# A change to a kernel

A Trainium2 kernel in Tile for eight cores. Each change is traced through the code before it is run; then its result is given, and at the end why.

## The inputs

From the reference program:

~~~python
kernel_name = 'mk_seq_postln_d1_jaxref_r8_bb4353'
~~~

The reference program's inputs, by name, type and shape, before any split over the cores:

~~~text
L0_attn_x: bfloat16 [2, 1024, 256]
L0_attn_Wq: bfloat16 [256, 2048]
L0_attn_Wk: bfloat16 [256, 512]
L0_attn_Wv: bfloat16 [256, 512]
L0_attn_Wo: bfloat16 [2048, 256]
L0_attn_head_scale: bfloat16 [1, 16, 1, 1]
L0_ffn_gamma: bfloat16 [256]
L0_ffn_beta: bfloat16 [256]
L0_ffn_mu: bfloat16 [256, 16, 128]
L0_ffn_scale: bfloat16 [1]
L0_ffn_W1: bfloat16 [16, 256, 64]
L0_ffn_b1: bfloat16 [16, 64]
L0_ffn_W2: bfloat16 [16, 64, 256]
L0_ffn_b2: bfloat16 [16, 256]
~~~

## The kernel

This version passes the check below.

~~~python
import contextlib
import math
import ml_dtypes
import numpy as np
from concourse import bass, mybir
from concourse.kernels.custom_comms.operand import DstId, remote_transfer
from concourse.libnrt import (
    TRN2_NUM_CORES_PER_NODE,
    PhysicalAddress,
    get_dma_mask_from_physical,
    logical_to_physical_core_id,
)
BF = mybir.dt.bfloat16
F32 = mybir.dt.float32
I32 = mybir.dt.int32
AF = mybir.ActivationFunctionType
ALU = mybir.AluOpType
AX = mybir.AxisListType
NODE = TRN2_NUM_CORES_PER_NODE
ARMS = 4 * NODE
LN_EPS = 1e-5
L2_EPS = 1e-12
GROUPS = [list(range(8))]
HEADS = ("core_b", "hbm")
def input_shard_spec():
    return {
        "L0_attn_x": ("core_a", None, None),
        "L0_attn_Wq": (None, HEADS),
        "L0_attn_Wk": (None, HEADS),
        "L0_attn_Wv": (None, HEADS),
        "L0_attn_Wo": (HEADS, None),
        "L0_attn_head_scale": (None, HEADS, None, None),
        "L0_ffn_mu": (None, HEADS, None),
        "L0_ffn_W1": (HEADS, None, None),
        "L0_ffn_b1": (HEADS, None),
        "L0_ffn_W2": (HEADS, None, None),
        "L0_ffn_b2": (HEADS, None),
    }
def _phys(node_parity):
    return [logical_to_physical_core_id(l, node_parity, trn_type="TRN2") for l in range(NODE)]
def _engines(src, dst, taken, count):
    free = get_dma_mask_from_physical(src, dst) & ~taken
    mine = [e for e in range(16) if free >> e & 1][:count]
    assert len(mine) == count
    return sum(1 << e for e in mine)
def group_send(tc, cc, sem, src_of, dst_of, own=None, local=None):
    for arm in tc.SwitchCoreId([mybir.EngineType.Pool], n=ARMS):
        phys = _phys(arm.node_id_4 & 1)
        lg = arm.logical % NODE
        me, taken, transfers = lg % 4, 0, []
        for r in range(4):
            if r == me:
                continue
            pd = phys[lg - me + r]
            mask = _engines(phys[lg], pd, taken, 4)
            taken |= mask
            pa = PhysicalAddress.from_phys(pd)
            transfers.append(
                remote_transfer(
                    dst_ids=[DstId(rid=pa.rid, pnc=pa.pnc)],
                    dma_engine_mask=mask,
                    remote_sem=sem.sem,
                    src=src_of(r),
                    dst=dst_of((me - r) % 4),
                )
            )
        cc.remote_dma_fused(transfers, local_sem=local)
        if own is not None:
            own(me)
GOT = 12
SAFE_SCORE = 60.0
SAFE_LOGIT = 40.0
def root_send(tc, cc, sem, src, dst_of, acquire, local=None):
    for arm in tc.SwitchCoreId([mybir.EngineType.Pool], n=ARMS):
        phys = _phys(arm.node_id_4 & 1)
        lg = arm.logical % NODE
        me = lg % 8
        pd = phys[lg - me]
        pa = PhysicalAddress.from_phys(pd)
        cc.remote_dma_fused(
            [
                remote_transfer(
                    dst_ids=[DstId(rid=pa.rid, pnc=pa.pnc)],
                    dma_engine_mask=_engines(phys[lg], pd, 0, 8),
                    remote_sem=sem.sem,
                    src=src,
                    dst=dst_of(me),
                )
            ],
            local_sem=local,
        )
        if me == 0:
            cc.wait_inc(sem, 64, acquire=[acquire])
def kernel(tc, ins, outs):
    nc = tc.nc
    N, D, DH, H = 1024, 256, 128, 4
    SCALE = 1.0 / math.sqrt(DH)
    x = ins["L0_attn_x"][:, :, :].flatten_outer_dims()
    out = outs[0][:, :, :].flatten_outer_dims()
    half = DH // 2
    inv_freq = 1.0 / 10000.0 ** (np.arange(0, DH, 2, dtype=np.float64) / DH)
    ang = np.arange(N, dtype=np.float64)[None, :] * inv_freq[:, None]
    ang = np.concatenate([ang[:, :512], ang[:, 512:]], axis=0)
    cs_np = np.stack([np.cos(ang), np.sin(ang)], axis=1)
    cs_d = nc.inline_tensor(cs_np.astype(ml_dtypes.bfloat16), name="rope_cs")
    with contextlib.ExitStack() as es:
        es.enter_context(
            tc.manual_schedule(
                engines={
                    mybir.EngineType.PE,
                    mybir.EngineType.Activation,
                    mybir.EngineType.DVE,
                    mybir.EngineType.Pool,
                    mybir.EngineType.SP,
                }
            )
        )
        cst = es.enter_context(tc.sbuf_pool(name="cst", bufs=1))
        wk = es.enter_context(tc.sbuf_pool(name="wk", bufs=2))
        big = es.enter_context(tc.psum_pool(name="big", bufs=2))
        sm = es.enter_context(tc.psum_pool(name="sm", bufs=4))
        V, A, G, PE = nc.vector, nc.scalar, nc.gpsimd, nc.tensor
        def mm(o, l, r, start=True, stop=True):
            PE.matmul(o, l, r, start=start, stop=stop)
        rsv = [cst.tile([128, 3, D], BF, name=f"rsv{c}") for c in range(2)]
        rso0 = [cst.tile([128, D], BF, name=f"own{c}") for c in range(2)]
        rxl = [cst.tile([128, 3, 257], F32, name=f"rxl{c}") for c in range(2)]
        rmu = cst.tile([128, 3, 2, 512], BF, name="rmu")
        rso = [cst.tile([128, 3, 2, D], BF, name=f"rso{q}") for q in range(2)]
        fin = cst.tile([128, 8, 2, D // 2], F32, name="fin")
        xs = cst.tile([128, 8, D], BF, name="xs")
        wq = cst.tile([128, 2, 512], BF, name="wq")
        wkk = cst.tile([128, 2, DH], BF, name="wkk")
        wv = cst.tile([128, 2, DH], BF, name="wv")
        csk = cst.tile([128, 2, 512], BF, name="csk")
        mus = cst.tile([128, 2, 512], BF, name="mus")
        xo = cst.tile([128, 2, D], BF, name="xo")
        wo = cst.tile([128, H, D], BF, name="wo")
        hs = cst.tile([128, H], BF, name="hs")
        gam = cst.tile([128, D], BF, name="gam")
        bet = cst.tile([128, D], BF, name="bet")
        scl = cst.tile([128, 1], BF, name="scl")
        w1 = cst.tile([128, 2, 4, 64], BF, name="w1")
        w2 = cst.tile([128, 2, D], BF, name="w2")
        b1 = cst.tile([128, 2], BF, name="b1")
        b2 = cst.tile([1, 4, D], BF, name="b2")
        xv = x.rearrange("(t p) d -> p t d", p=128)
        ld = nc.sync.dma_start
        ld(out=xs[:, 0:4, :], in_=xv[:, 0:4, :])
        A.dma_start(out=wkk[:], in_=ins["L0_attn_Wk"][:, :].rearrange("(k p) m -> p k m", p=128))
        ld(out=xs[:, 4:8, :], in_=xv[:, 4:8, :])
        A.dma_start(out=csk[:], in_=cs_d[:, :, :])
        A.dma_start(out=wq[:], in_=ins["L0_attn_Wq"][:, :].rearrange("(k p) m -> p k m", p=128))
        ld(out=wv[:], in_=ins["L0_attn_Wv"][:, :].rearrange("(k p) m -> p k m", p=128))
        ld(out=mus[:], in_=ins["L0_ffn_mu"][:, :, :].rearrange("(k p) e s -> p k (e s)", p=128))
        ld(out=scl[:], in_=ins["L0_ffn_scale"][:].partition_broadcast(128))
        ld(out=hs[:], in_=ins["L0_attn_head_scale"][:, :, :, :].rearrange("a h b c -> (a b c h)").partition_broadcast(128))
        ld(out=wo[:], in_=ins["L0_attn_Wo"][:, :].rearrange("(h p) m -> p h m", p=128))
        rank4 = nc.sync.partition_id() % 4
        for c in range(2):
            ld(out=xo[:, c, :], in_=x[bass.ds(rank4 * 128 + c * 512, 128), :])
        ld(out=gam[:], in_=ins["L0_ffn_gamma"][:].partition_broadcast(128))
        ld(out=bet[:], in_=ins["L0_ffn_beta"][:].partition_broadcast(128))
        for k in range(2):
            ld(out=w1[:, k], in_=ins["L0_ffn_W1"][:, k * 128 : (k + 1) * 128, :].rearrange("e p h -> p e h"))
        for q in range(2):
            ld(out=w2[:, q, :], in_=ins["L0_ffn_W2"][2 * q : 2 * q + 2, :, :].rearrange("e h d -> (e h) d"))
            ld(out=b1[:, q : q + 1], in_=ins["L0_ffn_b1"][2 * q : 2 * q + 2, :].rearrange("e h -> (e h)").unsqueeze(1))
        ld(out=b2[:], in_=ins["L0_ffn_b2"][:, :].unsqueeze(0))
        ones = cst.tile([128, 256], BF, name="ones")
        V.memset(ones[:], 1.0)
        idt = cst.tile([128, 128], BF, name="idt")
        G.affine_select(idt[:], ones[:, 0:128], pattern=[[1, 128]], base=0, channel_multiplier=-1, compare_op=ALU.is_equal, fill=0.0)
        onesf = cst.tile([128, 128], F32, name="onesf")
        V.memset(onesf[:], 1.0)
        idf = cst.tile([128, 128], F32, name="idf")
        G.affine_select(idf[:], onesf[:], pattern=[[1, 128]], base=0, channel_multiplier=-1, compare_op=ALU.is_equal, fill=0.0)
        mh = cst.tile([128, 8], F32, name="mh")
        V.memset(mh[:], -0.5)
        lnc = cst.tile([128, 2, 2], F32, name="lnc")
        V.memset(lnc[:, 0, 0:1], 1.0 + LN_EPS)
        V.memset(lnc[:, 0, 1:2], 1.0)
        V.memset(lnc[:, 1, 0:1], LN_EPS * LN_EPS)
        V.memset(lnc[:, 1, 1:2], LN_EPS)
        v = cst.tile([128, 8, 129], BF, name="v")
        V.memset(v[:, :, 128:129], 1.0)
        G.memset(fin[:], 0.0)
        oslow = cst.tile([128, H, N // 2], F32, name="oslow")
        G.memset(oslow[:], 0.0)
        oslow = oslow[:].rearrange("p h n -> p (h n)").bitcast(BF).rearrange("p (h n) -> p h n", h=H)
        blk2 = cst.tile([128, 2], BF, name="blk2")
        V.memset(blk2[:], 0.0)
        V.memset(blk2[0:64, 0:1], 1.0)
        V.memset(blk2[64:128, 1:2], 1.0)
        P = {(c, p): cst.tile([128, 4 * c + 4, 2, 512], BF, name=f"P{c}{p}") for c in range(2) for p in range(2)}
        slow_l = P[0, 0][:].rearrange("p j a i -> p (j a i)").bitcast(F32)
        slow_p = P[0, 1][:, 0:2].rearrange("p j a i -> p (j a i)")
        slow_t = P[0, 1][:, 2].rearrange("p a (n t) -> p (a n) t", t=128)
        slow_s = cst.tile([128, 4], F32, name="slow_s")
        finb = fin[:].rearrange("p r c d -> p (r c d)").bitcast(BF).rearrange("p (r c d) -> p r c d", r=8, c=2)
        cc = es.enter_context(
            tc.collective(
                replica_groups=GROUPS,
                shared_outs=[*[t[:] for t in rsv], *[t[:] for t in rxl], rmu[:], *[t[:] for t in rso], fin[:]],
                sems=12,
            )
        )
        S_RS, S_XL, S_MU, S_SO, S_FIN = (0, 1), (2, 3), 4, (5, 8), (6, 7)
        S_LOC = (9, 10, 11)
        def warm(ps, n):
            for _ in range(n):
                mm(ps[:, 0:256], ones[:, 0:128], ones[:])
        xT = cst.tile([128, 2, N], BF, name="xT")
        wp = sm.tile([128, 512], F32, name="wp", tag="m")
        warm(wp, 13)
        for q in range(4):
            pt = sm.tile([128, 2, 256], BF, name="pt", tag="m")
            for t in range(2):
                for k in range(2):
                    PE.transpose(pt[:, k, t * 128 : (t + 1) * 128], xs[:, 2 * q + t, k * 128 : (k + 1) * 128], idt[:])
            dst = xT[:, :, q * 256 : (q + 1) * 256]
            if q % 2:
                A.activation(dst, pt[:], AF.Copy)
            else:
                V.tensor_copy(dst, pt[:])
        csq = [cst.tile([128, 2, 512], BF, name=f"csq{c}") for c in range(2)]
        for hh in range(2):
            V.tensor_copy(csq[0][64 * hh : 64 * hh + 64], csk[0:64])
        wqd = cst.tile([128, 2, 2, 2, 2, 64], BF, name="wqd")
        for k in range(2):
            src = wq[:, k].rearrange("p (q a z d) -> p q a z d", q=2, a=2, z=2)
            for z in range(2):
                V.tensor_copy(wqd[:, k, 0, z], src[:, 0, :, z, :])
        for hh in range(2):
            G.tensor_copy(csq[1][64 * hh : 64 * hh + 64], csk[64:128])
        for k in range(2):
            src = wq[:, k].rearrange("p (q a z d) -> p q a z d", q=2, a=2, z=2)
            for z in range(2):
                G.tensor_copy(wqd[:, k, 1, z], src[:, 1, :, z, :])
        qrt = cst.tile([128, 2, 2, N], BF, name="qr")
        qr = [qrt[:, p] for p in range(2)]
        kc = cst.tile([128, 2, 512], BF, name="kc")
        kd = cst.tile([128, 2, 512], BF, name="kd")
        def q_proj(p, c, wide=False, defer=False):
            e = wk.tile([128, 2, 512], BF, name="e", bufs=4)
            if wide:
                ps = big.tile([128, 2, 512], F32, name="ps", tag="b")
                pss = [ps[:, z, :] for z in range(2)]
            else:
                pss = [sm.tile([128, 512], F32, name="pq", tag="m")[:] for z in range(2)]
            for z in range(2):
                for k in range(2):
                    mm(pss[z], wqd[:, k, p, z].rearrange("p a d -> p (a d)"), xT[:, k, c * 512 : c * 512 + 512], start=k == 0, stop=k == 1)
                if not wide and not (defer and z):
                    A.activation(e[:, z, :], pss[z], AF.Copy)
            if wide:
                A.activation(e[:], ps[:], AF.Copy)
            return (e, pss) if defer else e
        class Rope:
            def __init__(self, p, c, e):
                self.e, self.cs, self.dst = e, csq[c], qr[p][:, :, c * 512 : c * 512 + 512]
                self.t = wk.tile([128, 2, 512], BF, name="t")
                self.u = wk.tile([128, 2, 512], BF, name="u")
            def mul(self, pool=False):
                e, cs = self.e, self.cs
                V.tensor_tensor(out=self.t[:], in0=e[:], in1=cs[:, 0, :].unsqueeze(1).to_broadcast([128, 2, 512]), op=ALU.mult)
                if pool:
                    for z in (1, 0):
                        G.tensor_tensor(out=self.u[:, z], in0=e[:, z], in1=cs[:, 1, :], op=ALU.mult)
                else:
                    V.tensor_tensor(out=self.u[:], in0=e[:], in1=cs[:, 1, :].unsqueeze(1).to_broadcast([128, 2, 512]), op=ALU.mult)
                return self
            def add(self):
                V.tensor_tensor(out=self.dst[:, 0], in0=self.t[:, 0, :], in1=self.u[:, 1, :], op=ALU.subtract)
                V.tensor_tensor(out=self.dst[:, 1], in0=self.t[:, 1, :], in1=self.u[:, 0, :], op=ALU.add)
        def q_rope(p, c, e):
            Rope(p, c, e).mul().add()
        def v_proj(q):
            pv = sm.tile([128, 4, 128], F32, name="pv", tag="m")
            for t in range(4):
                for k in range(2):
                    j = 4 * q + t
                    mm(pv[:, t, :], xT[:, k, j * 128 : (j + 1) * 128], wv[:, k, :], start=k == 0, stop=k == 1)
            A.activation(v[:, 4 * q : 4 * q + 4, 0:128], pv[:], AF.Copy)
        psk = big.tile([128, 2, 512], F32, name="ps", tag="b")
        for z in range(2):
            for k in range(2):
                for c in range(2):
                    mm(psk[64 * c : 64 * c + 64, z, :], wkk[:, k, z * 64 : z * 64 + 64], xT[:, k, c * 512 : c * 512 + 512], start=k == 0, stop=k == 1)
        ke = wk.tile([128, 2, 512], BF, name="ke", bufs=1)
        kt = wk.tile([128, 2, 512], BF, name="t")
        ku = wk.tile([128, 2, 512], BF, name="u")
        for z in range(2):
            A.activation(ke[:, z], psk[:, z], AF.Copy)
            V.tensor_tensor(out=kt[:, z], in0=ke[:, z], in1=csk[:, 0, :], op=ALU.mult)
            V.tensor_tensor(out=ku[:, z], in0=ke[:, z], in1=csk[:, 1, :], op=ALU.mult)
        e00 = q_proj(0, 0, wide=True)
        e01 = q_proj(0, 1)
        v_proj(0)
        e11 = q_proj(1, 1)
        v_proj(1)
        e10, pss10 = q_proj(1, 0, defer=True)
        V.tensor_tensor(out=kc[:, 0], in0=kt[:, 0], in1=ku[:, 1], op=ALU.subtract)
        V.tensor_tensor(out=kc[:, 1], in0=kt[:, 1], in1=ku[:, 0], op=ALU.add)
        V.tensor_copy(kd[64:128], kc[0:64])
        Rope(0, 0, e00).mul(pool=True).add()
        sqs = {}
        def square(name, e, eng):
            sqs[name] = P[1, 1][:, len(sqs)]
            eng.tensor_tensor(out=sqs[name], in0=e[:], in1=e[:], op=ALU.mult)
        oT = cst.tile([128, H, N], BF, name="oT")
        prt = [cst.tile([128, 4, D], BF, name=f"prt{c}") for c in range(2)]
        def scores(c, p, j):
            off = max(0, j * 128 - c * 512)
            ps = big.tile([128, 2, 512], F32, name="ps", tag="b")
            jc, jj = j // 4, (j % 4) * 128
            for z in range(2):
                for a in range(2):
                    r = slice(64 * a, 64 * a + 64)
                    kt = kc if a == jc else kd
                    mm(ps[:, a, off:512], kt[r, z, jj : jj + 128], qr[p][r, z, c * 512 + off : c * 512 + 512], start=z == 0, stop=z == 1)
            A.activation(P[c, p][:, j, :, off:512], ps[:, :, off:512], AF.Exp, scale=SCALE)
            if j >= 4 * c:
                blk = P[c, p][:, j, :, off : off + 128]
                G.affine_select(blk, blk, pattern=[[0, 2], [1, 128]], base=0, channel_multiplier=-1, compare_op=ALU.is_ge, fill=0.0)
        class Av:
            def __init__(self, c, p, ib):
                self.c, self.p, self.ib = c, p, ib
                self.po = sm.tile([128, 2, 129], F32, name="po", tag="m")
            def half(self, a):
                c, ib = self.c, self.ib
                last = 4 * c + ib
                for j in range(last + 1):
                    mm(self.po[:, a, :], P[c, self.p][:, j, a, ib * 128 : (ib + 1) * 128], v[:, j, :], start=j == 0, stop=j == last)
                return self
            def norm(self, act=False):
                rz = wk.tile([128, 2], F32, name="rz")
                V.reciprocal(rz[:].unsqueeze(2), self.po[:, :, 128:129])
                on = wk.tile([128, 2, 128], BF, name="on", bufs=8)
                if act:
                    for a in range(2):
                        A.activation(on[:, a, :], self.po[:, a, 0:128], AF.Copy, scale=rz[:, a : a + 1])
                    return on
                V.tensor_tensor(out=on[:], in0=self.po[:, :, 0:128], in1=rz[:].unsqueeze(2).to_broadcast([128, 2, 128]), op=ALU.mult)
                return on
        def av_mm(c, p, ib):
            return Av(c, p, ib).half(0).half(1)
        def av(c, p, ib, act=False):
            return av_mm(c, p, ib).norm(act)
        def otr(c, p, i2, ons):
            pt = sm.tile([128, 2, 256], BF, name="pt", tag="m")
            for ii in range(2):
                for a in range(2):
                    PE.transpose(pt[:, a, ii * 128 : (ii + 1) * 128], ons[ii][:, a, :], idt[:])
            n0 = c * 512 + i2 * 256
            dst = oT[:, 2 * p : 2 * p + 2, n0 : n0 + 256]
            V.tensor_tensor(out=dst, in0=pt[:], in1=oslow[:, 2 * p : 2 * p + 2, n0 : n0 + 256], op=ALU.add)
        def wo_mm(c, i2):
            pw = sm.tile([128, 2, D], F32, name="pw", tag="m")
            order = [(ii, h) for hp in range(2) for ii in range(2) for h in (2 * hp, 2 * hp + 1)]
            for n, (ii, h) in enumerate(order):
                n0 = c * 512 + (2 * i2 + ii) * 128
                mm(pw[:, ii, :], oT[:, h, n0 : n0 + 128], wos[:, h, :], start=n == 0, stop=n == 7)
            return pw
        def send_rs(c):
            group_send(
                tc,
                cc,
                cc.sems[S_RS[c]],
                lambda r: prt[c][:, r, :],
                lambda k: rsv[c][:, k - 1, :],
                own=lambda me: G.tensor_copy(rso0[c][:], prt[c][:, me, :]),
                local=cc.sems[S_LOC[1]] if c == 0 else None,
            )
            cc.wait_inc(cc.sems[S_RS[c]], GOT, acquire=[rsv[c][:]])
        y = cst.tile([128, 2, D], F32, name="y")
        xnT = cst.tile([128, 2, 2, 128], BF, name="xnT")
        snd = [cst.tile([128, 257], F32, name=f"snd{c}") for c in range(2)]
        class Norm:
            def __init__(self, c):
                self.c = c
                self.sb = snd[c][:].bitcast(BF)
                self.xl = self.sb[:, 0:256]
                self.rn = snd[c][:, 256:257]
            def alloc(self):
                self.z = sm.tile([128, D], F32, name="z", tag="m")
            def stats(self):
                c, z = self.c, self.z
                mm(z[:], idt[:], xo[:, c, :], stop=False)
                mm(z[:], idt[:], rso0[c][:], start=False, stop=False)
                for r in range(3):
                    mm(z[:], idt[:], rsv[c][:, r, :], start=False, stop=r == 2)
                st = wk.tile([128, 6], F32, name="st")
                self.mv = mv = wk.tile([128, 2], F32, name="mv")
                V.bn_stats(st[:], z[:])
                V.bn_aggr(mv[:], st[:])
                vv = wk.tile([128, 2], F32, name="vv")
                self.rr = rr = wk.tile([128, 2], F32, name="rr")
                V.scalar_tensor_tensor(out=vv[:], in0=lnc[:, 0], scalar=mv[:, 1:2], in1=lnc[:, 1], op0=ALU.mult, op1=ALU.add)
                G.tensor_tensor(out=rr[:], in0=vv[:], in1=mh[:, 0:2], op=ALU.pow)
                self.tg = wk.tile([128, D], F32, name="tg")
                V.scalar_tensor_tensor(out=self.tg[:], in0=z[:], scalar=mv[:, 0:1], in1=gam[:], op0=ALU.subtract, op1=ALU.mult)
            def rows(self):
                V.scalar_tensor_tensor(out=self.xl, in0=self.tg[:], scalar=self.rr[:, 0:1], in1=bet[:], op0=ALU.mult, op1=ALU.add)
                sq = wk.tile([128, D], BF, name="sq")
                ss = wk.tile([128, 1], F32, name="ss")
                V.scalar_tensor_tensor(out=sq[:], in0=self.xl, scalar=1.0, in1=self.xl, op0=ALU.mult, op1=ALU.mult, accum_out=ss[:])
                V.tensor_scalar(out=ss[:], in0=ss[:], scalar1=L2_EPS * L2_EPS, scalar2=None, op0=ALU.max)
                G.tensor_tensor(out=self.rn, in0=ss[:], in1=mh[:, 0:1], op=ALU.pow)
            def flip(self):
                pt = sm.tile([128, 2, 128], BF, name="pt", tag="m")
                for k in range(2):
                    PE.transpose(pt[:, k, :], self.sb[:, k * 128 : (k + 1) * 128], idt[:])
                V.tensor_copy(self.sb[:, 256:512], pt[:].rearrange("p k n -> p (k n)"))
            def send(self):
                c = self.c
                group_send(tc, cc, cc.sems[S_XL[c]], lambda r: snd[c][:], lambda k: rxl[c][:, k - 1, :])
                cc.wait_inc(cc.sems[S_XL[c]], GOT, acquire=[rxl[c][:]])
            def rest(self):
                V.tensor_scalar(out=y[:, self.c, :], in0=self.z[:], scalar1=self.mv[:, 0:1], scalar2=self.rr[:, 1:2], op0=ALU.subtract, op1=ALU.mult)
                self.xn = wk.tile([128, D], BF, name="xn")
                V.tensor_scalar(out=self.xn[:], in0=self.xl, scalar1=self.rn, scalar2=None, op0=ALU.mult)
            def flip_xn(self):
                pt = sm.tile([128, 2, 128], BF, name="pt", tag="m")
                for k in range(2):
                    PE.transpose(pt[:, k, :], self.xn[:, k * 128 : (k + 1) * 128], idt[:])
                V.tensor_copy(xnT[:, :, self.c, :], pt[:])
        ET = cst.tile([128, 16, 2, 128], BF, name="ET")
        zn = cst.tile([128, 2], F32, name="zn")
        def combine_logits(c, s):
            pl = sm.tile([128, 4, 128], F32, name="pl", tag="m")
            for e in range(4):
                for k in range(2):
                    mm(pl[:, e, :], (rmu[:, s - 1] if s else mun[:])[:, k, e * 128 : (e + 1) * 128], xnT[:, k, c, :], start=k == 0, stop=k == 1)
            A.activation(ET[:, 4 * s : 4 * s + 4, c, :], pl[:], AF.Exp)
        def combine_norm(c):
            pz = sm.tile([128, 1], F32, name="pz", tag="m")
            for s in range(16):
                mm(pz[:], ET[:, s, c, :], ones[:, 0:1], start=s == 0, stop=s == 15)
            V.reciprocal(zn[:, c : c + 1], pz[:])
        mun = cst.tile([128, 2, 512], BF, name="mun")
        wos = cst.tile([128, H, D], BF, name="wos")
        msq = wk.tile([128, 2, 512], BF, name="msq", bufs=1)
        rs = wk.tile([128, 4], F32, name="rs")
        rsh = wk.tile([128, 2, 4], BF, name="rsh")
        r01 = Rope(0, 1, e01).mul(pool=True)
        V.tensor_copy(e10[:, 1, :], pss10[1])
        r01.add()
        for j in range(4):
            scores(0, 0, j)
        G.tensor_copy(kd[0:64], kc[64:128])
        square("e11", e11, G)
        square("k", ke, V)
        square("e00", e00, V)
        square("e01", e01, V)
        scores(1, 0, 0)
        scores(1, 0, 1)
        ons0 = [av(0, 0, 0), av(0, 0, 1)]
        q_rope(1, 1, e11)
        scores(1, 0, 2)
        ons0.append(av(0, 0, 2))
        square("e10", e10, V)
        scores(1, 0, 3)
        ons0.append(av(0, 0, 3))
        otr(0, 0, 0, ons0[0:2])
        pq = sm.tile([128, 5, 4, 2], F32, name="pq", tag="m")
        def row_sums(n, name):
            for b in range(4):
                for z in range(2):
                    mm(pq[:, n, b, :], sqs[name][:, z, b * 128 : (b + 1) * 128], blk2[:], start=z == 0, stop=z == 1)
        for n, name in enumerate(("k", "e00", "e01")):
            row_sums(n, name)
        scores(1, 0, 4)
        otr(0, 0, 1, ons0[2:4])
        row_sums(3, "e11")
        row_sums(4, "e10")
        mxs = cst.tile([128, 2], F32, name="mxs")
        pqf = pq[:].rearrange("p n b a -> p (n b a)")
        V.tensor_reduce(out=mxs[:, 0:1], in_=pqf[:, 0:8], axis=AX.X, op=ALU.max)
        V.tensor_reduce(out=mxs[:, 1:2], in_=pqf[:, 8:40], axis=AX.X, op=ALU.max)
        mxr = cst.tile([1, 2], F32, name="mxr")
        G.tensor_reduce(out=mxr[:], in_=mxs[:], axis=AX.C, op=ALU.max)
        bnd = cst.tile([1, 2], F32, name="bnd")
        V.tensor_tensor(out=bnd[:, 0:1], in0=mxr[:, 0:1], in1=mxr[:, 1:2], op=ALU.mult)
        V.tensor_tensor(out=bnd[:, 1:2], in0=scl[0:1], in1=scl[0:1], op=ALU.mult)
        safe = cst.tile([1, 2], I32, name="safe")
        V.tensor_scalar(out=safe[:, 0:1], in0=bnd[:, 0:1], scalar1=(SAFE_SCORE / SCALE) ** 2, scalar2=None, op0=ALU.is_le)
        V.tensor_scalar(out=safe[:, 1:2], in0=bnd[:, 1:2], scalar1=SAFE_LOGIT**2, scalar2=None, op0=ALU.is_le)
        V.tensor_tensor(out=msq[:], in0=mus[:], in1=mus[:], op=ALU.mult)
        scores(1, 0, 5)
        scores(1, 0, 6)
        ons = [av(1, 0, 0)]
        scores(1, 0, 7)
        scores(1, 1, 0)
        ons.append(av(1, 0, 1))
        pn = sm.tile([128, 4], F32, name="pn", tag="m")
        for s in range(4):
            for k in range(2):
                mm(pn[:, s : s + 1], msq[:, k, s * 128 : (s + 1) * 128], ones[:, 0:1], start=k == 0, stop=k == 1)
        nrm = wk.tile([128, 4], F32, name="nrm")
        V.tensor_scalar(out=nrm[:], in0=pn[:], scalar1=L2_EPS * L2_EPS, scalar2=None, op0=ALU.max)
        G.tensor_tensor(out=rs[:], in0=nrm[:], in1=mh[:, 0:4], op=ALU.pow)
        scores(1, 1, 1)
        scores(1, 1, 2)
        engines = [mybir.EngineType.PE, mybir.EngineType.Activation, mybir.EngineType.DVE, mybir.EngineType.Pool, mybir.EngineType.SP]
        def load_flag(n):
            return nc.values_load(safe[0:1, n : n + 1], engines=engines, min_val=0, max_val=1, skip_runtime_bounds_check_because="a comparison gives 0 or 1")
        safe_scores = load_flag(0)
        def shifted_exp(dst, src, z_out):
            nm = slow_s[:, 0:1]
            V.tensor_reduce(out=nm, in_=src, axis=AX.X, op=ALU.max)
            V.tensor_scalar(out=nm, in0=nm, scalar1=-1.0, scalar2=None, op0=ALU.mult)
            A.activation(dst, src, AF.Exp, bias=nm, accum_out=z_out)
        with tc.If(safe_scores < 1):
            q_rope(1, 0, e10)
            mask = P[1, 0][:, 0:2].rearrange("p j a i -> p (j a i)")[:, 0:1920]
            V.memset(mask, 0.0)
            G.affine_select(mask, mask, pattern=[[-1, 1920]], base=896, channel_multiplier=1, compare_op=ALU.is_ge, fill=-3.0e38)
            qb = P[0, 1][:, 3].rearrange("p a i -> p (a i)")[:, 0:512].rearrange("p (q z t) -> p q z t", q=2, z=2)
            with tc.For_i(0, N, 128) as i0:
                V.tensor_copy(qb, qrt[:, :, :, bass.ds(i0, 128)])
                for h in range(H):
                    p, a = divmod(h, 2)
                    r = slice(64 * a, 64 * a + 64)
                    ps = big.tile([128, 2, 512], F32, name="ps", tag="b")
                    for jc in range(2):
                        for z in range(2):
                            mm(ps[:, jc, :], qb[r, p, z, :], (kc if a == jc else kd)[r, z, :], start=z == 0, stop=z == 1)
                    L = slow_l[:, 0:N]
                    V.scalar_tensor_tensor(out=L, in0=ps[:].rearrange("p c j -> p (c j)"), scalar=SCALE, in1=mask[:, bass.ds(896 - i0, N)], op0=ALU.mult, op1=ALU.add)
                    shifted_exp(slow_p[:, 0:N], L, slow_s[:, 1:2])
                    V.reciprocal(slow_s[:, 2:3], slow_s[:, 1:2])
                    V.tensor_scalar(out=slow_p[:, 0:N], in0=slow_p[:, 0:N], scalar1=slow_s[:, 2:3], scalar2=None, op0=ALU.mult)
                    for j in range(8):
                        pt = sm.tile([128, 128], BF, name="pt", tag="m")
                        PE.transpose(pt[:], slow_p[:, j * 128 : (j + 1) * 128], idt[:])
                        V.tensor_copy(slow_t[:, j, :], pt[:])
                    po = sm.tile([128, 128], F32, name="po", tag="m")
                    for j in range(8):
                        mm(po[:], v[:, j, 0:128], slow_t[:, j, :], start=j == 0, stop=j == 7)
                    V.tensor_copy(oslow[:, h, bass.ds(i0, 128)], po[:])
            V.memset(v[:, :, 0:128], 0.0)
            V.memset(qrt[:], 0.0)
            V.memset(e10[:], 0.0)
            V.memset(P[1, 0][:], 1.0)
            V.memset(P[1, 1][:, 0:3], 1.0)
            for on in ons:
                V.memset(on[:], 0.0)
            V.tensor_copy(oT[:, 0:2, 0:512], oslow[:, 0:2, 0:512])
        V.tensor_tensor(out=rs[:], in0=rs[:], in1=scl[:].to_broadcast([128, 4]), op=ALU.mult)
        V.tensor_copy(rsh[:, 0], rs[:])
        V.tensor_tensor(out=rsh[:, 1], in0=rs[:], in1=rsh[:, 0], op=ALU.subtract)
        ons.append(av(1, 0, 2))
        scores(1, 1, 3)
        otr(1, 0, 0, ons[0:2])
        prs = sm.tile([128, 512], F32, name="prs", tag="m")
        for s in range(4):
            for l in range(2):
                mm(prs[:, s * 128 : (s + 1) * 128], rsh[:, l, s : s + 1].to_broadcast([128, 128]), idt[:], start=l == 0, stop=l == 1)
        scores(1, 1, 4)
        V.tensor_tensor(out=mun[:], in0=mus[:], in1=prs[:].unsqueeze(1).to_broadcast([128, 2, 512]), op=ALU.mult)
        G.tensor_tensor(out=wos[:], in0=wo[:], in1=hs[:].unsqueeze(2).to_broadcast([128, H, D]), op=ALU.mult)
        ons.append(av(1, 0, 3))
        q_rope(1, 0, e10)
        scores(1, 1, 5)
        otr(1, 0, 1, ons[2:4])
        scores(1, 1, 6)
        ons = [av(1, 1, 0)]
        scores(1, 1, 7)
        group_send(tc, cc, cc.sems[S_MU], lambda r: mun[:], lambda k: rmu[:, k - 1])
        cc.wait_inc(cc.sems[S_MU], GOT, acquire=[rmu[:]])
        ons.append(av(1, 1, 1))
        scores(0, 1, 0)
        ons.append(av(1, 1, 2))
        otr(1, 1, 0, ons[0:2])
        scores(0, 1, 1)
        ons.append(av(1, 1, 3, True))
        pw = wo_mm(1, 0)
        A.activation(prt[1][:, 0:2, :], pw[:], AF.Copy)
        scores(0, 1, 2)
        otr(1, 1, 1, ons[2:4])
        ons1 = [av(0, 1, 0)]
        pw = wo_mm(1, 1)
        V.tensor_copy(prt[1][:, 2, :], pw[:, 0, :])
        A.activation(prt[1][:, 3, :], pw[:, 1, :], AF.Copy)
        send_rs(1)
        nB, nA = Norm(1), Norm(0)
        scores(0, 1, 3)
        ons1 += [av(0, 1, 1, True), av(0, 1, 2)]
        otr(0, 1, 0, ons1[0:2])
        ons1.append(av(0, 1, 3, True))
        pw0 = wo_mm(0, 0)
        otr(0, 1, 1, ons1[2:4])
        A.activation(prt[0][:, 0:2, :], pw0[:], AF.Copy)
        nB.alloc()
        nB.stats()
        pw1 = wo_mm(0, 1)
        V.tensor_copy(prt[0][:, 2, :], pw1[:, 0, :])
        A.activation(prt[0][:, 3, :], pw1[:, 1, :], AF.Copy)
        send_rs(0)
        nB.rows()
        nB.flip()
        nB.send()
        nB.rest()
        nB.flip_xn()
        si = big.tile([128, 2, 512], F32, name="si", tag="b")
        pzs = sm.tile([128, 4], F32, name="pzs", tag="m")
        def rows_of(c, r):
            return rxl[c][:, r - 1, :] if r else snd[c][:]
        def dispatch_logits(c, r):
            row = rows_of(c, r).bitcast(BF)
            pl = sm.tile([128, 512], F32, name="pl", tag="m")
            for k in range(2):
                mm(pl[:], row[:, 256 + 128 * k : 384 + 128 * k], mun[:, k, :], start=k == 0, stop=k == 1)
            E = wk.tile([128, 512], BF, name="E", bufs=4)
            A.activation(E[:], pl[:], AF.Exp, scale=rows_of(c, r)[:, 256:257])
            return E
        def dispatch_sum(c, r, E, first, last):
            row = rows_of(c, r).bitcast(BF)
            for ex in range(4):
                mm(pzs[:, ex : ex + 1], E[:, ex * 128 : (ex + 1) * 128], ones[:, 0:1], start=first and ex == 0, stop=last and ex == 3)
            for k in range(2):
                mm(si[:, k, :], row[:, k * 128 : (k + 1) * 128], E[:], start=first, stop=last)
        def combine_slots(c, slots, of, first, last):
            for n, (s, rhs) in enumerate(zip(slots, of)):
                mm(pcs[c][:], ET[:, s, c, :], rhs, start=first and n == 0, stop=last and n == len(slots) - 1)
        combine_logits(1, 0)
        combine_logits(1, 1)
        safe_logits = load_flag(1)
        nA.alloc()
        nA.stats()
        combine_logits(1, 2)
        combine_logits(1, 3)
        E0 = dispatch_logits(1, 0)
        nA.rows()
        nA.flip()
        nA.send()
        nA.rest()
        E1 = dispatch_logits(1, 1)
        dispatch_sum(1, 0, E0, True, False)
        combine_norm(1)
        E2 = dispatch_logits(1, 2)
        dispatch_sum(1, 1, E1, False, False)
        E3 = dispatch_logits(1, 3)
        dispatch_sum(1, 2, E2, False, False)
        nA.flip_xn()
        E0 = dispatch_logits(0, 0)
        dispatch_sum(1, 3, E3, False, False)
        b1f = cst.tile([128, 2], F32, name="b1f")
        V.tensor_copy(b1f[:], b1[:])
        dispatch_sum(0, 0, E0, False, False)
        E1, E2, E3 = [dispatch_logits(0, r) for r in (1, 2, 3)]
        dispatch_sum(0, 1, E1, False, False)
        dispatch_sum(0, 2, E2, False, False)
        dispatch_sum(0, 3, E3, False, True)
        dmy = cst.tile([128, 2], F32, name="dmy")
        A.activation(dmy[:], b1f[:], AF.Gelu)
        sT = cst.tile([128, 2, 512], BF, name="sT")
        rz4 = cst.tile([128, 4], F32, name="rz4")
        rzh = cst.tile([128, 2, 4], BF, name="rzh")
        rzs = cst.tile([128, 2, 128], F32, name="rzs")
        hn = cst.tile([128, 2, 128], F32, name="hn")
        hT = cst.tile([128, 2, 128], BF, name="hT")
        so = cst.tile([128, 2, 2, D], BF, name="so")
        V.reciprocal(rz4[:], pzs[:])
        V.tensor_copy(rzh[:, 0], rz4[:])
        V.tensor_tensor(out=rzh[:, 1], in0=rz4[:], in1=rzh[:, 0], op=ALU.subtract)
        V.tensor_copy(sT[:, :, 0:256], si[:, :, 0:256])
        prz = sm.tile([128, 2, 128], F32, name="prz", tag="m")
        for q in range(2):
            for l in range(2):
                for e in range(2):
                    ex = 2 * q + e
                    mm(prz[64 * e : 64 * e + 64, q, :], rzh[:, l, ex : ex + 1].to_broadcast([128, 64]), idt[:], start=l == 0, stop=l == 1)
        A.activation(rzs[:], prz[:], AF.Copy)
        A.activation(sT[:, :, 256:512], si[:, :, 256:512], AF.Copy)
        with tc.If(safe_logits < 1):
            blocks = [(c, r) for c in (1, 0) for r in range(4)]
            LT = slow_l[:, 0:1024].rearrange("p (n t) -> p n t", n=8)
            with tc.For_i(0, 512, 128) as s0:
                for n, (c, r) in enumerate(blocks):
                    row = rows_of(c, r).bitcast(BF)
                    pl = sm.tile([128, 128], F32, name="pl", tag="m")
                    for k in range(2):
                        mm(pl[:], row[:, 256 + 128 * k : 384 + 128 * k], mun[:, k, bass.ds(s0, 128)], start=k == 0, stop=k == 1)
                    ls = slow_l[:, 1024:1152]
                    V.tensor_scalar(out=ls, in0=pl[:], scalar1=rows_of(c, r)[:, 256:257], scalar2=None, op0=ALU.mult)
                    pt = sm.tile([128, 128], F32, name="pt", tag="m")
                    PE.transpose(pt[:], ls, idf[:])
                    V.tensor_copy(LT[:, n, :], pt[:])
                shifted_exp(slow_p[:, 0:1024], slow_l[:, 0:1024], slow_s[:, 1:2])
                V.reciprocal(slow_s[:, 2:3], slow_s[:, 1:2])
                V.tensor_scalar(out=slow_p[:, 0:1024], in0=slow_p[:, 0:1024], scalar1=slow_s[:, 2:3], scalar2=None, op0=ALU.mult)
                for n in range(8):
                    pt = sm.tile([128, 128], BF, name="pt", tag="m")
                    PE.transpose(pt[:], slow_p[:, n * 128 : (n + 1) * 128], idt[:])
                    V.tensor_copy(slow_t[:, n, :], pt[:])
                for k in range(2):
                    po = sm.tile([128, 128], F32, name="po", tag="m")
                    for n, (c, r) in enumerate(blocks):
                        mm(po[:], rows_of(c, r).bitcast(BF)[:, k * 128 : (k + 1) * 128], slow_t[:, n, :], start=n == 0, stop=n == 7)
                    V.tensor_copy(sT[:, k, bass.ds(s0, 128)], po[:])
            V.memset(rzs[:], 1.0)
            A.activation(dmy[:], b1f[:], AF.Gelu)
        psos = []
        def b2_row(q):
            pso = big.tile([128, 2, 512], F32, name="pso", tag="b")
            psos.append(pso)
            for e in range(2):
                mm(pso[:, e, 0:D], ones[0:1, 0:128], b2[0:1, 2 * q + e, :], stop=False)
        b2_row(0)
        for q in range(2):
            ph = sm.tile([128, 128], F32, name="ph", tag="m")
            for k in range(2):
                for e in range(2):
                    ex = 2 * q + e
                    mm(ph[64 * e : 64 * e + 64, :], w1[:, k, ex, :], sT[:, k, ex * 128 : (ex + 1) * 128], start=k == 0, stop=k == 1)
            V.tensor_tensor(out=hn[:, q], in0=ph[:], in1=rzs[:, q], op=ALU.mult)
            A.activation(hT[:, q, :], hn[:, q, :], AF.Gelu, bias=b1f[:, q : q + 1])
        b2_row(1)
        for q in range(2):
            pso = psos[q]
            for e in range(2):
                mm(pso[:, e, 0:D], hT[64 * e : 64 * e + 64, q, :], w2[64 * e : 64 * e + 64, q, :], start=False)
            if q == 0:
                V.tensor_copy(so[:, q], pso[:, :, 0:D])
            else:
                A.activation(so[:, q], pso[:, :, 0:D], AF.Copy)
            group_send(tc, cc, cc.sems[S_SO[q]], lambda r: so[:, q], lambda k: rso[q][:, k - 1], local=cc.sems[S_LOC[0]] if q == 0 else None)
            cc.wait_inc(cc.sems[S_SO[q]], GOT, acquire=[rso[q][:]])
        for s in range(4):
            combine_logits(0, s)
        own = [so[:, ex // 2, ex % 2, :] for ex in range(4)]
        combine_norm(0)
        with tc.If(safe_logits < 1):
            for c in (1, 0):
                for s in range(4):
                    pl = sm.tile([128, 512], F32, name="pl", tag="m")
                    for k in range(2):
                        mm(pl[:], xnT[:, k, c, :], (rmu[:, s - 1] if s else mun[:])[:, k, :], start=k == 0, stop=k == 1)
                    V.tensor_copy(slow_l[:, s * 512 : (s + 1) * 512], pl[:])
                shifted_exp(slow_p, slow_l, slow_s[:, 1:2])
                V.reciprocal(zn[:, c : c + 1], slow_s[:, 1:2])
                for s in range(16):
                    pt = sm.tile([128, 128], BF, name="pt", tag="m")
                    PE.transpose(pt[:], slow_p[:, s * 128 : (s + 1) * 128], idt[:])
                    V.tensor_copy(ET[:, s, c, :], pt[:])
        pcs = {c: sm.tile([128, D], F32, name="pc", tag="m") for c in (1, 0)}
        combine_slots(1, range(4), own, True, False)
        combine_slots(0, range(4), own, True, False)
        for c in (1, 0):
            for q in range(2):
                slots = [4 + 4 * r + 2 * q + e for r in range(3) for e in range(2)]
                combine_slots(c, slots, [rso[q][:, r, e, :] for r in range(3) for e in range(2)], False, q == 1)
        o, mv, vv, rr, res = {}, {}, {}, {}, {}
        for c in (1, 0):
            o[c] = wk.tile([128, D], F32, name=f"o{c}")
            V.scalar_tensor_tensor(out=o[c][:], in0=pcs[c][:], scalar=zn[:, c : c + 1], in1=y[:, c, :], op0=ALU.mult, op1=ALU.add)
            st = wk.tile([128, 6], F32, name="st")
            mv[c] = wk.tile([128, 2], F32, name=f"mv{c}")
            V.bn_stats(st[:], o[c][:])
            V.bn_aggr(mv[c][:], st[:])
            vv[c] = wk.tile([128, 1], F32, name=f"vv{c}")
            rr[c] = wk.tile([128, 1], F32, name=f"rr{c}")
            V.tensor_scalar(out=vv[c][:], in0=mv[c][:, 1:2], scalar1=LN_EPS, scalar2=None, op0=ALU.add)
            G.tensor_tensor(out=rr[c][:], in0=vv[c][:], in1=mh[:, 0:1], op=ALU.pow)
        for c in (1, 0):
            res[c] = cst.tile([128, D], BF, name=f"res{c}")
            V.tensor_scalar(out=res[c][:], in0=o[c][:], scalar1=mv[c][:, 0:1], scalar2=rr[c][:], op0=ALU.subtract, op1=ALU.mult)
            root_send(
                tc,
                cc,
                cc.sems[S_FIN[c]],
                res[c][:],
                lambda me: finb[:, me, c, :],
                finb[:, :, c, :],
                local=cc.sems[S_LOC[2]] if c == 1 else None,
            )
        cc.wait_inc(cc.sems[S_LOC[0]], GOT, acquire_for_writing=[so[:, 0]], block_collective=True)
        cc.wait_inc(cc.sems[S_LOC[1]], GOT, acquire_for_writing=[prt[0][:]], block_collective=True)
        cc.wait_inc(cc.sems[S_LOC[2]], 8, acquire_for_writing=[res[1][:]], block_collective=True)
        ov = out.rearrange("(b c g p) d -> c p b g d", b=2, c=2, g=4)
        for c in (1, 0):
            for b in range(2):
                (nc.sync if b == 0 else nc.scalar).dma_start(out=ov[c, :, b], in_=finb[:, 4 * b : 4 * b + 4, c, :])
~~~

## The check

Each version is built for the chip and then run in the instruction-level simulator with its race detector on. The run must end, and the outputs must be finite and agree with the reference within bounds. A version can fail by a data race, a semaphore race, a deadlock, NaN or inf, wrong values, a read of memory that it has not written, or a refusal by the build. The simulator fills memory that was never written with NaN and refuses most reads of bytes that still belong to an earlier tile. Tile gives a tile its slot at its first write; tiles of one tag take their slots in the order in which the code first writes them, while other ready work may be reordered; a deadlock over slots is found when the kernel is built.

## Change 1, to the kernel above

~~~diff
--- before.py
+++ after.py
@@ -398,6 +398,8 @@
                 self.rr = rr = wk.tile([128, 2], F32, name="rr")
                 V.scalar_tensor_tensor(out=vv[:], in0=lnc[:, 0], scalar=mv[:, 1:2], in1=lnc[:, 1], op0=ALU.mult, op1=ALU.add)
                 G.tensor_tensor(out=rr[:], in0=vv[:], in1=mh[:, 0:2], op=ALU.pow)
+            def centre(self):
+                c, z, mv = self.c, self.z, self.mv
                 self.tg = wk.tile([128, D], F32, name="tg")
                 V.scalar_tensor_tensor(out=self.tg[:], in0=z[:], scalar=mv[:, 0:1], in1=gam[:], op0=ALU.subtract, op1=ALU.mult)
             def rows(self):
@@ -597,10 +599,14 @@
         pw1 = wo_mm(0, 1)
         V.tensor_copy(prt[0][:, 2, :], pw1[:, 0, :])
         A.activation(prt[0][:, 3, :], pw1[:, 1, :], AF.Copy)
+        nB.centre()
         send_rs(0)
         nB.rows()
+        idle = big.tile([128, 512], F32, name="idle", tag="b")
+        warm(idle, 8)
         nB.flip()
         nB.send()
+        warm(idle, 9)
         nB.rest()
         nB.flip_xn()
         si = big.tile([128, 2, 512], F32, name="si", tag="b")
@@ -623,19 +629,20 @@
                 mm(si[:, k, :], row[:, k * 128 : (k + 1) * 128], E[:], start=first, stop=last)
         def combine_slots(c, slots, of, first, last):
             for n, (s, rhs) in enumerate(zip(slots, of)):
-                mm(pcs[c][:], ET[:, s, c, :], rhs, start=first and n == 0, stop=last and n == len(slots) - 1)
+                mm(pcs[c], ET[:, s, c, :], rhs, start=first and n == 0, stop=last and n == len(slots) - 1)
+        nA.alloc()
+        nA.stats()
+        nA.centre()
         combine_logits(1, 0)
         combine_logits(1, 1)
         safe_logits = load_flag(1)
-        nA.alloc()
-        nA.stats()
+        E0 = dispatch_logits(1, 0)
         combine_logits(1, 2)
-        combine_logits(1, 3)
-        E0 = dispatch_logits(1, 0)
         nA.rows()
         nA.flip()
         nA.send()
         nA.rest()
+        combine_logits(1, 3)
         E1 = dispatch_logits(1, 1)
         dispatch_sum(1, 0, E0, True, False)
         combine_norm(1)
@@ -655,6 +662,18 @@
         dispatch_sum(0, 3, E3, False, True)
         dmy = cst.tile([128, 2], F32, name="dmy")
         A.activation(dmy[:], b1f[:], AF.Gelu)
+        def slow_combine(c):
+            for s in range(4):
+                pl = sm.tile([128, 512], F32, name="pl", tag="m")
+                for k in range(2):
+                    mm(pl[:], xnT[:, k, c, :], (rmu[:, s - 1] if s else mun[:])[:, k, :], start=k == 0, stop=k == 1)
+                V.tensor_copy(slow_l[:, s * 512 : (s + 1) * 512], pl[:])
+            shifted_exp(slow_p, slow_l, slow_s[:, 1:2])
+            V.reciprocal(zn[:, c : c + 1], slow_s[:, 1:2])
+            for s in range(16):
+                pt = sm.tile([128, 128], BF, name="pt", tag="m")
+                PE.transpose(pt[:], slow_p[:, s * 128 : (s + 1) * 128], idt[:])
+                V.tensor_copy(ET[:, s, c, :], pt[:])
         sT = cst.tile([128, 2, 512], BF, name="sT")
         rz4 = cst.tile([128, 4], F32, name="rz4")
         rzh = cst.tile([128, 2, 4], BF, name="rzh")
@@ -662,10 +681,12 @@
         hn = cst.tile([128, 2, 128], F32, name="hn")
         hT = cst.tile([128, 2, 128], BF, name="hT")
         so = cst.tile([128, 2, 2, D], BF, name="so")
+        idle2 = big.tile([128, 512], F32, name="idle", tag="b")
         V.reciprocal(rz4[:], pzs[:])
         V.tensor_copy(rzh[:, 0], rz4[:])
         V.tensor_tensor(out=rzh[:, 1], in0=rz4[:], in1=rzh[:, 0], op=ALU.subtract)
         V.tensor_copy(sT[:, :, 0:256], si[:, :, 0:256])
+        warm(idle2, 3)
         prz = sm.tile([128, 2, 128], F32, name="prz", tag="m")
         for q in range(2):
             for l in range(2):
@@ -701,6 +722,7 @@
                         mm(po[:], rows_of(c, r).bitcast(BF)[:, k * 128 : (k + 1) * 128], slow_t[:, n, :], start=n == 0, stop=n == 7)
                     V.tensor_copy(sT[:, k, bass.ds(s0, 128)], po[:])
             V.memset(rzs[:], 1.0)
+            slow_combine(1)
             A.activation(dmy[:], b1f[:], AF.Gelu)
         psos = []
         def b2_row(q):
@@ -722,40 +744,28 @@
             pso = psos[q]
             for e in range(2):
                 mm(pso[:, e, 0:D], hT[64 * e : 64 * e + 64, q, :], w2[64 * e : 64 * e + 64, q, :], start=False)
-            if q == 0:
-                V.tensor_copy(so[:, q], pso[:, :, 0:D])
-            else:
-                A.activation(so[:, q], pso[:, :, 0:D], AF.Copy)
+            V.tensor_copy(so[:, q], pso[:, :, 0:D])
             group_send(tc, cc, cc.sems[S_SO[q]], lambda r: so[:, q], lambda k: rso[q][:, k - 1], local=cc.sems[S_LOC[0]] if q == 0 else None)
             cc.wait_inc(cc.sems[S_SO[q]], GOT, acquire=[rso[q][:]])
+        A.activation(dmy[:, 0:1], ones[:, 0:1], AF.Exp)
         for s in range(4):
             combine_logits(0, s)
         own = [so[:, ex // 2, ex % 2, :] for ex in range(4)]
+        pc = big.tile([128, 2, 512], F32, name="pc", tag="b")
+        pcs = {c: pc[:, c, 0:D] for c in (1, 0)}
+        combine_slots(1, range(4), own, True, False)
         combine_norm(0)
         with tc.If(safe_logits < 1):
+            slow_combine(0)
+        combine_slots(0, range(4), own, True, False)
+        for q in range(2):
             for c in (1, 0):
-                for s in range(4):
-                    pl = sm.tile([128, 512], F32, name="pl", tag="m")
-                    for k in range(2):
-                        mm(pl[:], xnT[:, k, c, :], (rmu[:, s - 1] if s else mun[:])[:, k, :], start=k == 0, stop=k == 1)
-                    V.tensor_copy(slow_l[:, s * 512 : (s + 1) * 512], pl[:])
-                shifted_exp(slow_p, slow_l, slow_s[:, 1:2])
-                V.reciprocal(zn[:, c : c + 1], slow_s[:, 1:2])
-                for s in range(16):
-                    pt = sm.tile([128, 128], BF, name="pt", tag="m")
-                    PE.transpose(pt[:], slow_p[:, s * 128 : (s + 1) * 128], idt[:])
-                    V.tensor_copy(ET[:, s, c, :], pt[:])
-        pcs = {c: sm.tile([128, D], F32, name="pc", tag="m") for c in (1, 0)}
-        combine_slots(1, range(4), own, True, False)
-        combine_slots(0, range(4), own, True, False)
-        for c in (1, 0):
-            for q in range(2):
                 slots = [4 + 4 * r + 2 * q + e for r in range(3) for e in range(2)]
                 combine_slots(c, slots, [rso[q][:, r, e, :] for r in range(3) for e in range(2)], False, q == 1)
         o, mv, vv, rr, res = {}, {}, {}, {}, {}
         for c in (1, 0):
             o[c] = wk.tile([128, D], F32, name=f"o{c}")
-            V.scalar_tensor_tensor(out=o[c][:], in0=pcs[c][:], scalar=zn[:, c : c + 1], in1=y[:, c, :], op0=ALU.mult, op1=ALU.add)
+            V.scalar_tensor_tensor(out=o[c][:], in0=pcs[c], scalar=zn[:, c : c + 1], in1=y[:, c, :], op0=ALU.mult, op1=ALU.add)
             st = wk.tile([128, 6], F32, name="st")
             mv[c] = wk.tile([128, 2], F32, name=f"mv{c}")
             V.bn_stats(st[:], o[c][:])
@@ -764,9 +774,15 @@
             rr[c] = wk.tile([128, 1], F32, name=f"rr{c}")
             V.tensor_scalar(out=vv[c][:], in0=mv[c][:, 1:2], scalar1=LN_EPS, scalar2=None, op0=ALU.add)
             G.tensor_tensor(out=rr[c][:], in0=vv[c][:], in1=mh[:, 0:1], op=ALU.pow)
+            if c == 1:
+                nb = wk.tile([128, 1], F32, name="nb")
+                G.tensor_scalar(out=nb[:], in0=mv[1][:, 0:1], scalar1=rr[1][:], scalar2=-1.0, op0=ALU.mult, op1=ALU.mult)
         for c in (1, 0):
             res[c] = cst.tile([128, D], BF, name=f"res{c}")
-            V.tensor_scalar(out=res[c][:], in0=o[c][:], scalar1=mv[c][:, 0:1], scalar2=rr[c][:], op0=ALU.subtract, op1=ALU.mult)
+            if c == 1:
+                A.activation(res[1][:], o[1][:], AF.Identity, bias=nb[:], scale=rr[1][:])
+            else:
+                V.tensor_scalar(out=res[c][:], in0=o[c][:], scalar1=mv[c][:, 0:1], scalar2=rr[c][:], op0=ALU.subtract, op1=ALU.mult)
             root_send(
                 tc,
                 cc,
~~~

### Trace

1. The diff in order.
   - `Norm.stats` is split. `centre` now makes `tg` (wk tag, 2 buffers) and reads `z` in PSUM.
   - `nB.centre()` comes after the `prt[0]` copies. `idle` (big, tag "b") gets 8 and then 9 warm matmuls.
   - `combine_slots` uses `pcs[c]` as an access pattern. `nA.alloc/stats/centre` move up, `E0` moves up and `combine_logits(1,3)` moves down.
   - `slow_combine(c)` is defined. It uses tag "m", `slow_l`, `slow_p`, `slow_s`, `zn` and `ET`.
   - `idle2` (tag "b") gets three warm matmuls. `slow_combine(1)` is added to the first logits `If`.
   - Both `so` copies go to Vector, and a dummy Exp is written to `dmy[:, 0:1]`.
   - `pc` in big replaces two "m" tiles. The combine order changes and the second `If` shrinks to c=0.
   - `nb` (wk) is new, and `res[1]` is made on ScalarE.

2. The split of `stats`. `tg` needs `z`, `mv` and `gam`. `self.mv` is set in `stats`, which precedes `centre` for both objects. `rows` reads `self.tg`: `nB.centre()` precedes `nB.rows()`, and `nA.centre()` precedes `nA.rows()`. `nB.z` stays live until `nB.rest()`, as before. `pw1` is then a second "m" tile, and the two fit in four slots.

3. The slots of tag "b". A slot is the largest tile, `[128, 2, 512]` fp32, which is 4 KiB or two banks. Two slots take four banks, and the four "m" slots take the other four.
   - First writes run: `ps` of `scores(0,1,3)`, `idle`, `si`, `idle2`, `pso` 0, `pso` 1, `pc`.
   - `idle` follows score tiles whose only reader is the Exp on ScalarE, already queued. It is free after the ninth matmul of the second warm call.
   - `si` is first written in `dispatch_sum(1, 0, E0, True, False)`, and a slot is free by then.
   - `idle2` is written after the last `dispatch_sum`, while `si` may still be read, so it takes the other slot.
   - Could `pso` 1 wait for ever? The two `pso` tiles need the slots of `idle2` and `si`. `idle2` ends with three PE matmuls. `si` ends with the two `sT` copies, both queued before `b2_row`.
   - `pc` needs one `pso` slot. The `V.tensor_copy(so[:, q], ...)` lines free them and depend on nothing later. There is no cycle.

4. Warm matmuls. `ps[:, 0:256]` lies in one bank and operands `ones[:, 0:128]` and `ones[:]` are set by memset. Neither idle tile is read. With start=True each clears written-bits only in its own bank, as the Trainium skill's PSUM page states; `z` and `si` lie elsewhere.

5. The "m" slots around the moved Norm lines. First writes: `nA.z`, pl(1,0), pl(1,1), pl of `E0`, pl(1,2), the `flip` pt, pl(1,3), pl of `E1`, `pzs`, pz. Every pl has one ScalarE reader queued directly after it, and pt has one Vector copy. `nA.z` is live until `nA.rest()`, so at most one long-lived tile stands beside transient ones until `pzs`. `nA.z` is freed before `pzs` is written.

6. Could the earlier `nA.stats()` hang across cores? PE now waits for `rsv[0]` before `combine_logits(1, 0)`. `rsv[0]` is fed by the peers' `send_rs(0)`, which precedes `nB.rows()` in every program. That send needs `prt[0]`, made before this PE wait. `nB.send()` also precedes it. Every core can therefore feed its peers before it blocks.

7. The moved logits. `E0` uses `rows_of(1, 0)`, the local `snd[1]`, filled by `nB.flip()` and `nB.rows()`. The tag "E" has four buffers; E0 and E1 are live together before the first `dispatch_sum`. `combine_norm(1)` reads slots 0 to 15 of `ET` for c=1. `combine_logits` writes 0:4, 4:8, 8:12 and 12:16, the last one now after `nA.rest()` but before `combine_norm(1)`. All 16 are written.

8. `slow_combine(1)` in the first `If`. It reads `xnT[:, k, 1]` and `rmu`, acquired at the MU wait. `slow_l` holds 4·2·512 bf16, or 2048 fp32; s = 0, 1, 3 write 0:512, 512:1024, 1536:2048. `slow_p` holds 2048 bf16, and 16 slices of 128 cover it. It follows the loop that used the same scratch, so ordinary dependencies order the reuse. It overwrites `zn[:, 1:2]` and `ET[:, s, 1, :]` after `combine_norm(1)`. Does a later line undo it? `combine_logits(0, s)` writes c=0 only, and `combine_norm(0)` writes `zn[:, 0:1]` only. The values hold.

9. `slow_combine(0)` follows `combine_norm(0)` and precedes `combine_slots(0, ...)`, so the fast weights do not reach `pc` for c=0. The group of c=1 is open in `pc` across this `If`, whose PE writes go to "m" banks. Nothing there clears the bits of `pc`.

10. `pc` itself. `pc[:, c, 0:D]` starts at byte 0 or 2048 of the slot, so each c has its own bank.
    - The first `own` matmul of c=1 has start, and so has the first of c=0. The two clears cannot meet.
    - In the new loop q=0 runs c=1 and c=0 with six slots each, then q=1 does the same with stop on n=5. For q=0, r=0 the slots are 4 and 5; for q=1, r=2 they are 14 and 15. The totals are 4+12 = 16 per c.
    - Vector reads the bank of c=1 while PE may write the bank of c=0. Different banks run clean by that same PSUM page.
    - `pcs` is defined before the first call of `combine_slots`, and the reader also drops `[:]`.

11. The `so` copies. Vector reads PSUM and writes bf16 to SBUF, legal for both q. Sends still follow the copies, with unchanged semaphores and the same local wait of 12. The dummy Exp writes `dmy[:, 0:1]`, which nobody reads, from initialised `ones`.

12. `nb` and `res[1]`. On Pool, `nb` = mean·rr·(−1), from SBUF operands only: `mv[1]` by Vector and `rr[1]` by the preceding Pool pow. Both use the same partitions, hence the same Q7 core per row, and Tile adds the dependency. ScalarE gives rr·o + nb = (o − mean)·rr, the old formula. The skill's ScalarE page gives `func(scale * in + bias)` with per-partition pointers for both. `res[1]` is written once before `root_send`, and its local wait of 8 stays. `nb` adds a few bytes in two buffers.

13. Forecast: no step leaves an open fault. The riskiest new access is `pc`, open across an `If` in a two-slot pool. The separate banks and the `so` copies that free the `pso` slots close it. A small doubt remains over the builder's acceptance of the Pool `tensor_scalar`. The version should pass.

Verdict before the run: it passes the check (chance of passing: 87 in 100).

### Result

The version passed the check.

## Why change 1 passed

A near version deadlocked:

~~~text
concourse.bass_interp.DeadlockException: Deadlock detected!
Tile pl_6313 (needed by I-6312, BassTileConditionalBlock from kernel.py::757) is waiting for a slot of tag 'm' of pool 'sm' (bufs=4); only 1 of that tag's slots is held (by pc_6288), but this control-flow block can't start until as many are free as its body uses.
If the tiles on a line above must be live at the same time, raise bufs= for their tag or give some of them another tag.
Core 0, ins I-6381, InstMatmult from kernel.py::124 deadlocked waiting for instruction I-6335, InstTensorCopy from kernel.py::676 to complete in instruction I-6381
[cut]
~~~

From that version to this one:

~~~diff
--- before.py
+++ after.py
@@ -630,5 +630,5 @@
         def combine_slots(c, slots, of, first, last):
             for n, (s, rhs) in enumerate(zip(slots, of)):
-                mm(pcs[c][:], ET[:, s, c, :], rhs, start=first and n == 0, stop=last and n == len(slots) - 1)
+                mm(pcs[c], ET[:, s, c, :], rhs, start=first and n == 0, stop=last and n == len(slots) - 1)
         nA.alloc()
         nA.stats()
@@ -752,5 +752,6 @@
             combine_logits(0, s)
         own = [so[:, ex // 2, ex % 2, :] for ex in range(4)]
-        pcs = {c: sm.tile([128, D], F32, name="pc", tag="m") for c in (1, 0)}
+        pc = big.tile([128, 2, 512], F32, name="pc", tag="b")
+        pcs = {c: pc[:, c, 0:D] for c in (1, 0)}
         combine_slots(1, range(4), own, True, False)
         combine_norm(0)
@@ -765,5 +766,5 @@
         for c in (1, 0):
             o[c] = wk.tile([128, D], F32, name=f"o{c}")
-            V.scalar_tensor_tensor(out=o[c][:], in0=pcs[c][:], scalar=zn[:, c : c + 1], in1=y[:, c, :], op0=ALU.mult, op1=ALU.add)
+            V.scalar_tensor_tensor(out=o[c][:], in0=pcs[c], scalar=zn[:, c : c + 1], in1=y[:, c, :], op0=ALU.mult, op1=ALU.add)
             st = wk.tile([128, 6], F32, name="st")
             mv[c] = wk.tile([128, 2], F32, name=f"mv{c}")
~~~

The easiest place to break was the accumulator that stays open across `with tc.If(safe_logits < 1): slow_combine(0)`. `combine_slots(1, range(4), own, True, False)` opens the c=1 sum before that block and the remote slots close it after, so its tile holds a slot throughout.

The passing version takes that tile from the other pool: `pc = big.tile([128, 2, 512], F32, name="pc", tag="b")`, with `pcs = {c: pc[:, c, 0:D] for c in (1, 0)}`. The block's own tiles `pl` and `pt` use tag "m" of `sm`, so none of its four slots is held by `pc`.

The near version wrote `sm.tile([128, D], F32, name="pc", tag="m")`. Its message says the control-flow block "can't start until as many are free as its body uses" and that one "m" slot is held "by pc_6288". The held tile is read only after the block, so the slot cannot come free first. The rule comes from the message: a conditional whose body first writes all the tiles of the tag that it uses, as here, needs its body's slots free before it starts. With one of the four slots held, three were free and the block still could not start, so its body, which writes four `pl` and sixteen `pt` tiles, needs all four.

In `big`, the two halves of `pc` are 2048 bytes apart, one bank each, so the start of c=0 does not clear the bits of c=1 (PSUM page).

The trace in hindsight. The forecast was right. Steps 9, 10 and 13 decided it: they place `pc` in `big`, outside the "m" tiles of the `If`. They miss the slot rule for conditional blocks; for the group open across the `If`, step 9 tests only written-bits, and step 3 checks ordinary slot reuse.

Step 5 does not show its claim that "`nA.z` is freed before `pzs` is written". `pzs` is allocated before `nA.alloc()`, but its first write is in `dispatch_sum(1, 0, E0, True, False)`, after `nA.rest()` is issued; issue order alone does not show that the Vector read has completed. The version does not need the claim: with `nA.z` and `pzs` both live, two of the four "m" slots remain for the transient tiles.

The pass settles step 13's doubt on the Pool `tensor_scalar`. Step 4's clearing of written-bits on a chip: not run.

To carry over. When a PSUM accumulator is first written before a Tile `If` and read after it, check that the block's body does not need every slot of the tag that the accumulator holds.
